# A change to a kernel

A Trainium2 kernel in Tile. Each change is traced through the code before it is run; then its result is given, and at the end why.

## The inputs

From the reference program:

~~~python
kernel_name = 'mk_gps_d2_gnn_r16_a771d1'
~~~

The reference program's inputs, by name, type and shape:

~~~text
x: float32 [625, 1024]
src: int32 [20000]
dst: int32 [20000]
edge_type_8: int32 [20000]
L0_gnn_weight: float32 [8, 1024, 1024]
L0_gnn_root: float32 [1024, 1024]
L0_gnn_bias: float32 [1024]
L0_gnn_w_gate: float32 [2048, 1024]
L0_gnn_b_gate: float32 [1024]
L0_mix_Wq: float32 [1024, 1024]
L0_mix_bq: float32 [1024]
L0_mix_Wk: float32 [1024, 1024]
L0_mix_bk: float32 [1024]
L0_mix_Wv: float32 [1024, 1024]
L0_mix_bv: float32 [1024]
L0_mix_Wo: float32 [1024, 1024]
L0_mix_bo: float32 [1024]
L0_ffn_q_nw: float32 [255, 1024]
L0_ffn_q_nb: float32 [255]
L0_ffn_q_w1: float32 [256, 1024, 16]
L0_ffn_q_b1: float32 [256, 16]
L0_ffn_q_w2: float32 [256, 16, 1024]
L0_ffn_q_b2: float32 [256, 1024]
L0_ffn_k_nw: float32 [255, 1024]
L0_ffn_k_nb: float32 [255]
L0_ffn_k_w1: float32 [256, 1024, 16]
L0_ffn_k_b1: float32 [256, 16]
L0_ffn_k_w2: float32 [256, 16, 1024]
L0_ffn_k_b2: float32 [256, 1024]
L0_ffn_v_nw: float32 [255, 1024]
L0_ffn_v_nb: float32 [255]
L0_ffn_v_w1: float32 [256, 1024, 16]
L0_ffn_v_b1: float32 [256, 16]
L0_ffn_v_w2: float32 [256, 16, 1024]
L0_ffn_v_b2: float32 [256, 1024]
L0_ffn_f_nw: float32 [255, 1024]
L0_ffn_f_nb: float32 [255]
L0_ffn_f_w1: float32 [256, 1024, 16]
L0_ffn_f_b1: float32 [256, 16]
L0_ffn_f_w2: float32 [256, 16, 1024]
L0_ffn_f_b2: float32 [256, 1024]
L1_gnn_W: float32 [1024, 1024]
L1_gnn_b: float32 [1024]
L1_mix_Wq: float32 [1024, 1024]
L1_mix_bq: float32 [1024]
L1_mix_Wk: float32 [1024, 1024]
L1_mix_bk: float32 [1024]
L1_mix_Wv: float32 [1024, 1024]
L1_mix_bv: float32 [1024]
L1_mix_Wo: float32 [1024, 1024]
L1_mix_bo: float32 [1024]
L1_ffn_index_b: int32 [128]
L1_ffn_index_t: int32 [128]
L1_ffn_sw1: float32 [512, 1024]
L1_ffn_sb1: float32 [512]
L1_ffn_sw2: float32 [512, 1024]
L1_ffn_sb2: float32 [512]
L1_ffn_sw3: float32 [1024, 512]
L1_ffn_sb3: float32 [1024]
L1_ffn_s_ln_g: float32 [512]
L1_ffn_s_ln_b: float32 [512]
L1_ffn_sg_w: float32 [1, 1024]
L1_ffn_sg_b: float32 [1]
L1_ffn_eg_w: float32 [8, 1024]
L1_ffn_eg_b: float32 [8]
L1_ffn_exp_bias: float32 [8]
L1_ffn_ew1: float32 [8, 512, 1024]
L1_ffn_eb1: float32 [8, 512]
L1_ffn_ew2: float32 [8, 512, 1024]
L1_ffn_eb2: float32 [8, 512]
L1_ffn_ew3: float32 [8, 1024, 512]
L1_ffn_eb3: float32 [8, 1024]
L1_ffn_sel_ln_g: float32 [512]
L1_ffn_sel_ln_b: float32 [512]
~~~

## The kernel

This version passes the check below. Parts that the changes do not touch are left out, as marked.

~~~python
from contextlib import ExitStack, contextmanager
import concourse.bass as bass
import concourse.tile as tile
from concourse import mybir
from concourse._compat import with_exitstack
F32 = mybir.dt.float32
F16 = mybir.dt.float16
I32 = mybir.dt.int32
AF = mybir.ActivationFunctionType
OP = mybir.AluOpType
AX = mybir.AxisListType.X
PSUM = bass.MemoryType.PSUM
ENG = mybir.EngineType
P = 128
N = 625
NP = 640
D = 1024
KC = 8
TT = 5
LAST = N - 4 * P
SX = 1024.0
SW = 1024.0
NE = 20000
EC = 157
NG = 40
CAP = 5
NS = NG * CAP
FAR = float(1 << 20)
WIN = 64
OW = 688
SPLIT = ((0, 512), (512, N))
PASSES = ((0, 0), (1, 0), (0, 1))
def rows(t):
    return P if t < TT - 1 else LAST
def windows():
    out = []
    for sb in range(TT):
        rate = NE * rows(sb) / N / 8.0
        w = []
        for ch in range(CAP):
            u = [(P * c + s * 5.0 * (P * c) ** 0.5) / rate for c, s in ((ch, -1), (ch + 1, 1))]
            lo, hi = (int(N * min(max(v, 0.0), 1.0) ** 2) for v in u)
            w.append((min(lo, N - P) // 4 * 4, N if u[1] >= 1.0 or ch == CAP - 1 else (hi + 4) // 4 * 4))
        out.append(w)
# ... lines 45 to 47 left out
class Net:
    def __init__(self, ctx, tc, I, out, dump=None, upto=99):
        self.ctx, self.tc, self.nc, self.I, self.out = ctx, tc, tc.nc, I, out
        self.dump = dump or {}
        self.upto = upto
    def pools(self):
# ... lines 54 to 61 left out
        self.psA = ctx.enter_context(tc.tile_pool(name="psA", bufs=4, space=PSUM))
        self.psB = ctx.enter_context(tc.tile_pool(name="psB", bufs=2, space=PSUM))
        self.big = ctx.enter_context(tc.tile_pool(name="big", bufs=1))
    def slot(self, tag, shape, dt, name, bufs=None):
        return self.big.tile(shape, dt, tag=tag, name=name, **({} if bufs is None else {"bufs": bufs}))
    def kb4(self, shape, dt, name):
        return self.x4.tile(shape, dt, tag="x4", name=name)
    def row_tile(self, t, name):
        x = self.kb4([P, D], F32, f"{name}{t}")
# ... lines 71 to 77 left out
    def pb(self, name):
        return self.psB.tile([P, D], F32, tag="psB", name=name)
    def drows(self, name):
        return self.dram.tile([NP, D], F32, name=name)
    def iota(self, shape, pattern, base, mul, dt, name, pool=None):
        t = (pool or self.const).tile(shape, dt, tag=name, name=name)
# ... lines 84 to 93 stand in the diff
            try:
                next(gen)
            except StopIteration as e:
                return e.value
    @contextmanager
    def after(self, *ins):
        with ExitStack() as st:
            for i in ins:
                st.enter_context(self.tc.issue_after(i.ins))
            yield
    def consts(self):
        nc, c = self.nc, self.const
        self.jp = self.w([P, P], F32, "jp")
        nc.gpsimd.iota(self.jp, pattern=[[1, P]], base=0, channel_multiplier=-1,
                       allow_small_or_imprecise_dtypes=True)
        self.lidi = self.iota([P, 32], [[128, 32]], 0, 1, I32, "lidi", self.big)
        self.lidp = self.iota([P, TT], [[P, TT]], 0, 1, I32, "lidp", self.big)
        self.lid2 = self.iota([P, 2], [[P, 2]], 0, 1, F32, "lid2", self.big)
        self.tok16 = self.iota([P, TT], [[P, TT]], 0, 1, F16, "tok16", self.big)
        self.ident = c.tile([P, P], F32, name="ident")
        nc.vector.tensor_scalar(self.ident, self.jp, 0.0, None, op0=OP.is_equal)
        self.tri = c.tile([P, P], F16, name="tri")
        nc.vector.tensor_scalar(self.tri, self.jp, 0.0, None, op0=OP.is_gt)
# ... lines 117 to 133 stand in the diff
            self.nc.tensor.transpose(ps[:n, k, :m], x[:m, k * n:(k + 1) * n], self.ident[:m, :m])
        return ps
    def tslot(self, tag, name):
        return self.slot(tag, [P, TT, 2, KC, P], F16, name)
    def lhs(self, xT, a, k, t):
        m = rows(t)
        return xT[:, t, a, k, :m] if len(xT.shape) == 5 else xT[:, a, k, t * P:t * P + m]
    def mm_cols(self, ps, w, xT, a, k, part, start, stop):
        n0, n1 = SPLIT[part]
        out = ps[:, n0:n1]
        if len(xT.shape) == 4:
            x = xT[:, a, k, n0:n1]
        elif part == 0:
# ... lines 147 to 150 left out
    def to_T(self, xT, x, t, scale):
        m = rows(t)
        ps = self.transpose(x, m)
        return self.split(xT[:, t, 0, :, :m], xT[:, t, 1, :, :m], ps[:, :, :m], scale)
    def acc_n(self, ps, pairs, t, nk=KC, part=(True, True)):
        m = rows(t)
        n = len(pairs) * nk * 3
        i = 0
# ... lines 159 to 166 stand in the diff
        for half in range(2):
            w = self.w_half(ap, half, scale, name, nk // 2)
            for t in range(TT):
                ps = self.pa(f"pn_{name}_{half}_{t}")
                self.acc_n(ps, [(xT, w)], t, nk)
                i = evac(ps, t, half)
                if fill:
                    with self.after(*([i] if i is not None else [])):
# ... lines 175 to 185 stand in the diff
                ps = self.pa(f"pr_{name}_{half}_{t}")
                self.acc_n(ps, [(xT, w[half])], t)
                i = evac(ps, t, half)
                with self.after(i):
                    if half == 1:
                        now()
                    if fill:
                        fill.pop(0)()
        for f in fill:
            f()
    def prod_t(self, xT, ap, evac, scale=SW, name="w"):
        nc = self.nc
        for half in range(2):
            w = self.w_half(ap, half, scale, name)
# ... lines 200 to 218 left out
        nc.vector.tensor_scalar(y.bitcast(I32), v.bitcast(I32), 1, None, op0=OP.arith_shift_right)
# ... lines 220 to 241 left out
        nc.vector.tensor_scalar(y.bitcast(I32), v.bitcast(I32), 1, None, op0=OP.arith_shift_right)
# ... lines 243 to 260 left out
    def mix(self, xT, alloc_x, pre, mode, swq, first=None, fill=((), ()), done=None):
        nc = self.nc
        kN = self.slot("t3", [P, TT, D], F32, pre + "kN")
        bk = self.slot("t4", [P, 2, D], F32, pre + "bkb")
        bk, bo = bk[:, 0], bk[:, 1]
        if first is None:
            self.bcast(pre + "bk", out=bk)
        sq = 1.0 / (SX * swq)
        def ev_k(ps, t, half):
# ... lines 270 to 272 left out
            nc.vector.scalar_tensor_tensor(u[:m], ps[:m], sq, bk[:m, c], op0=OP.mult, op1=OP.add)
            e = self.w([P, 512], F32, "ke")
            nc.vector.tensor_scalar(e[:m], u[:m], 0.0, None, op0=OP.min)
            nc.scalar.activation(e[:m], e[:m], AF.Exp)
            return nc.vector.scalar_tensor_tensor(kN[:m, t, c], u[:m], 0.0, e[:m], op0=OP.max, op1=OP.add)
# ... lines 278 to 289 stand in the diff
        def ev_v(ps, t, half):
            m = rows(t)
            return nc.vector.scalar_tensor_tensor(vN[:m, t, half * 4:half * 4 + 4, :128],
                                                  ps[:m].rearrange("p (a b) -> p a b", b=P), 1.0 / (SX * SW),
                                                  bv[:m, halfs(half)].rearrange("p (a b) -> p a b", b=P),
                                                  op0=OP.mult, op1=OP.add)
        self.prod_n(xT, self.I[pre + "Wv"], ev_v, SW, "v", fill=fill[1])
        bd = self.slot("t6", [P, KC, 130], F32, pre + "bd")
        nc.vector.memset(bd, 0.0)
        for h in range(KC):
            ps = self.pa(f"kv{h}")
# ... lines 301 to 308 left out
        qT = self.slot("t3", [P, KC, N], F32, pre + "qT")
# ... lines 310 to 340 left out
        X = alloc_x()
        if first is None:
            bo = self.bcast(pre + "bo")
            nc.gpsimd.tensor_tensor(X, X, bo[:, None, :].to_broadcast([P, TT, D]), op=OP.add)
        self.prod_n(oT, self.I[pre + "Wo"], self.add_n(X, 1.0 / (64.0 * SW)), SW, "o",
                    fill=[] if done is None else [lambda: None] * TT + [lambda t=t: done(X, t) for t in range(TT)])
        return X
    def sort_edges(self):
        nc, tc, c = self.nc, self.tc, self.big
        ws = self.slot("t5", [P, 5120], I32, "sortws")
# ... lines 351 to 354 left out
        fill = self.w([P, NS], I32, "fill")
# ... lines 356 to 373 left out
        base = r[10].bitcast(F32)
        nc.vector.tensor_scalar(base, g, NG - 0.5, FAR, op0=OP.is_gt, op1=OP.mult)
        nc.vector.scalar_tensor_tensor(base, g, float(CAP), base, op0=OP.mult, op1=OP.add)
        yield
        oh = ws[:, 12 * EC:12 * EC + EC * NG // 2].bitcast(F16).rearrange("p (a b) -> p a b", b=NG)
# ... lines 379 to 393 left out
        rk = r[9].bitcast(F32)
        addr = c.tile([P, EC], I32, tag="c2", name="addr")
        steps = [(c0, min(c0 + 24, EC)) for c0 in range(0, EC, 24)]
        def before(i):
            c0, c1 = steps[i]
            mm = []
# ... lines 400 to 405 left out
        mm = before(0)
        prev = []
# ... lines 408 to 442 left out
        nc.vector.tensor_reduce(self.e_max, rk, op=OP.max, axis=AX)
# ... lines 444 to 470 left out
        self.ioh = self.iota([P, NP], [[1, NP]], 0, 0, F16, "ioh", c)
# ... lines 472 to 535 left out
        ps = self.pa("any" + name)
# ... lines 537 to 541 left out
    def prod_slow(self, xT, ap, evac, scale, name):
        for half in range(2):
            for t in range(TT):
                ps = self.pa("slow")
                for q in range(4):
                    raw = self.kb4([P, 2, 512], F32, "sraw")
                    self.nc.sync.dma_start(raw, ap[half, :, 2 * q:2 * q + 2, :])
                    hl = self.kb4([P, 2, 2, 512], F16, "shl")
# ... lines 550 to 556 left out
    def rgcn_all(self, U, urd, xnd, most, xT, xTd):
        nc, tc = self.nc, self.tc
        with tc.If(most > 0):
            for t in range(TT):
                nc.sync.dma_start(U[:, t, :], urd[t * P:t * P + P, :])
            ws = self.kb4([P, 6, EC], I32, "eall")
# ... lines 563 to 624 left out
    def gnn0(self, xT, xN, X, xnd, ready, done):
# ... lines 626 to 635 left out
        self.ring = self.slot("t3", [P, 3, TT, N], F16, "aring")
# ... lines 637 to 640 left out
        def part():
# ... lines 642 to 654 left out
        def last():
# ... lines 656 to 660 left out
            most.append(self.any_over(mx[:, 0:1], 0.5, "edges"))
            for t in range(TT):
                a = self.w([P, N], F32, "af")
                nc.scalar.activation(a, self.atot[:, t], AF.Copy)
                nc.scalar.dma_start(self.atd[:, t * N:(t + 1) * N], a)
            x2 = self.tslot("t3", "xT2")
            nc.scalar.dma_start(x2.rearrange("p t a k n -> p (t a k n)"), xTd)
            most.append(x2)
        self.rgcn(xN, U, A, last)
        most, xT = most
        gate = lambda half: (self.w_half(self.I["L0_gate_x"], half, 256.0, "gx"),
# ... lines 672 to 678 stand in the diff
            self.to_T(uT, U[:, t], t, 256.0)
            d = U[:m, t]
            nc.scalar.activation(d, d, AF.Tanh)
            for a in range(2):
                nc.vector.scalar_tensor_tensor(d, xN[:m, a, t], -1.0 / SX, d, op0=OP.mult, op1=OP.add)
            e = self.kb4([P, D], F32, "ge")
            nc.gpsimd.tensor_tensor(e[:m], d, bg[:m], op=OP.mult)
            nc.gpsimd.tensor_tensor(X[:m, t], X[:m, t], e[:m], op=OP.add)
        def begin(t, half):
            ps = self.pa(f"gate{half}_{t}")
            self.acc_n(ps, [(xT, w[0])], t, part=(True, False))
            return ps
        def end(ps, t, half):
            m = rows(t)
            c = halfs(half)
            self.acc_n(ps, [(uT, w[1])], t, part=(False, True))
            e = self.w([P, 512], F32, "gz")
            nc.vector.scalar_tensor_tensor(e[:m], ps[:m], 2.0 ** -18, U[:m, t, c], op0=OP.mult, op1=OP.mult)
            return nc.vector.tensor_tensor(X[:m, t, c], X[:m, t, c], e[:m], op=OP.add)
        ps = []
        for t in range(TT):
            if t < 4:
                ps.append(begin(t, 0))
            turn(t)
        for t in range(TT):
            if t == 4:
                ps.append(begin(t, 0))
# ... lines 706 to 715 stand in the diff
        xN = self.slot("t2", [P, 2, TT, D], F16, "xN")
        xr = self.drows("xr")
        xnd = self.drows("xnd")
        def first(t, bo):
# ... lines 720 to 734 stand in the diff
            X = self.slot("t5", [P, TT, D], F32, "X")
            for t in range(TT):
                nc.scalar.dma_start(X[:, t, :], xr[t * P:t * P + P, :])
            return X
        X = self.mix(xT, alloc_x, "L0_mix_", 0, 256.0, first, ([lambda: None] * 3 + [step] * 7, [step] * 10))
        self.gnn0(xT, xN, X, xnd, ready, done)
        return X
    def leaf_consts(self):
        nc, big = self.nc, self.big
# ... lines 744 to 757 left out
        raw = self.kb4([P, 644], F32, "treeraw")
        nc.gpsimd.dma_start(raw, self.I["tree"])
        self.tree = big.tile([P, 2, 322], F16, name="tree")
# ... lines 761 to 769 left out
    def node_load(self, tree):
        raws = []
        for q in range(2):
            raws.append(self.kb4([P, 4, 255], F32, f"nr{q}{tree}"))
            self.nc.gpsimd.dma_start(raws[q], self.I[f"nw_{tree}"][:, 4 * q:4 * q + 4, :])
        return raws
    def node_split(self, raws, name, early):
        if early:
            hls = [(self.slot("t6", [P, 2, 6, 255], F16, "nwa" + name), 0, 6),
                   (self.slot("m2", [P, 2, 2, 255], F16, "nwb" + name, 2), 6, 8)]
        else:
            hls = [(self.kb4([P, 2, 4, 255], F16, f"nw{q}{name}"), 4 * q, 4 * q + 4) for q in range(2)]
        w = []
        for q in range(2):
            for hl, k0, k1 in hls:
                a, b = max(k0, 4 * q), min(k1, 4 * q + 4)
                if a < b:
                    self.split(hl[:, 0, a - k0:b - k0], hl[:, 1, a - k0:b - k0], raws[q][:, a - 4 * q:b - 4 * q], SW)
                    w += [(hl, k - k0) for k in range(a, b)]
        return w
    def decide(self, xT, tree, sx, name, w, last=None):
# ... lines 791 to 795 left out
        oh = self.w([P, 2, NP], F16, "ohT")
        ev = self.w([P, TT, 65], F16, "ev")
        for part, n0, n1, n2, t0, t1 in ((0, 0, 512, 512, 0, 4), (1, 512, N, NP, 4, 5)):
# ... lines 799 to 801 left out
            for j, m in ((0, P), (1, P - 1)):
                ps = self.pb(f"nd{name}{j}")
                i = 0
                for k in range(KC):
                    for a, b in PASSES:
                        hl, kk = w[k]
                        mm = self.mm_cols(ps[:m], hl[:, b, kk, j * P:j * P + m], xT, a, k, part, i == 0, i == 23)
# ... lines 809 to 833 left out
    def leaf_row(self, d, name):
        lrow = self.slot("m1", [P, 704], F16, "lrow_" + name, 3)
        self.nc.gpsimd.dma_start(lrow, bass.AP(tensor=d.tensor, offset=d.offset, ap=[[0, P], [1, 704]]))
# ... lines 837 to 844 left out
        ps = self.pb("perm" + name)
# ... lines 846 to 860 left out
    def route(self, xT, tree, sx, w, extra=None, last=None, ev=None, early=None):
        nc, big = self.nc, self.big
# ... lines 863 to 866 left out
        ps = self.pb("rank" + tree)
        pr = ps[:, :160].rearrange("p (t b) -> p t b", t=TT)
        po = ps[:, 160:192]
# ... lines 870 to 891 left out
        gi = big.tile([P, nx, TT], I32, name="gi_" + tree)
        for j in range(nx):
            if extra is not None and j == nx - 1:
                nc.vector.tensor_scalar(gi[:, j], pv[:, :, j], 255.0, None, op0=OP.min)
            else:
                last = nc.vector.tensor_copy(gi[:, j], pv[:, :, j])
        lrow = self.slot("m1", [P, 704], F16, "lrow_" + tree, 3)
# ... lines 899 to 907 left out
        return dict(tree=tree, gi=gi[:, 0], all=gi, lrow=lrow, offI=offI, pos=pos, over=over, lf=lf,
                    last=last, early=early, m=[])
# ... lines 910 to 931 left out
    def leaf_weights(self, W, b, r2, R):
# ... lines 933 to 935 left out
        r2 = self.wraw.tile([P, D], F32, tag="wraw", name="w2") if r2 is None else r2
        nc.sync.dma_start(r2, W[b, :, D:])
        late = [R["last"], R["lastg"]] if b < 8 else []
        s1 = self.wsp.tile([P, 2, KC, P], F16, tag="wsp", name="s1")
        with self.after(*(R["early"][0] if b < 4 else late)):
            self.split(s1[:, 0], s1[:, 1], r1, SW)
        s2 = self.wsp.tile([P, 2, KC, P], F16, tag="wsp", name="s2")
        s2f = s2.rearrange("p a k n -> p a (k n)")
        with self.after(*(R["early"][1] if b < 4 else late)):
            if b % 2 or b < 4:
                nc.scalar.activation(s2f[:, 0], r2, AF.Copy)
# ... lines 947 to 953 stand in the diff
        for k in range(0, KC, 2):
            nc.gpsimd.memset(O[:, k:k + 2], 0.0)
        b1 = self.b1[tree]
        W = self.I["leaf_" + tree]
        def first(b):
            s1, s2, mp = self.leaf_weights(W, b, raw2(b), R)
            off = nc.values_load(R["offI"][0:1, b:b + 1], engines=[ENG.DVE, ENG.Activation], min_val=0, max_val=N - 1,
                                 skip_runtime_bounds_check_because="a count of tokens before a block")
            xw = self.slot("m2", [P, 16, WIN], F16, "xw", 2)
            nc.vector.tensor_copy(xw, XsT[:, :, bass.ds(off, WIN)])
            ph = self.pa("ph")
            n = 0
            for k in range(KC):
                for a, c in PASSES:
                    mm = nc.tensor.matmul(ph[:, :WIN], s1[:, c, k, :], xw[:, 8 * a + k, :], start=n == 0, stop=n == 23)
                    n += 1
            hb = self.slot("m3", [P, WIN * 2], F32, "hb", 3)
            h = hb[:, :WIN]
            hs = hb[:, WIN:].bitcast(F16).rearrange("p (a n) -> p a n", a=2)
            ma = nc.scalar.activation(h, ph[:, :WIN], act, bias=b1[:, b:b + 1], scale=1.0 / (sx * SW))
            mv = nc.vector.scalar_tensor_tensor(h, R["lrow"][:, bass.ds(off, WIN)], self.lid[:, b:b + 1], h,
                                                op0=OP.is_equal, op1=OP.mult)
            R["m"].append((mp, mm, ma, mv))
            self.split(hs[:, 0], hs[:, 1], h, 64.0)
            return s2, hs, off
        def second(s2, hs, off):
            po = self.psA.tile([P, KC, WIN], F32, tag="psA", name="po")
# ... lines 981 to 987 stand in the diff
            if prev is not None:
                second(*prev)
            prev = cur
            with self.after(*R["m"][b]):
                while spent < budget:
                    c = next(fill, None)
                    if c is None:
                        break
                    spent += c
            spent -= budget
        second(*prev)
        if after is not None:
            after(O)
# ... lines 1001 to 1007 stand in the diff
        nc.vector.memset(O, 0.0)
        b1 = self.b1[tree]
        W = self.I["leaf_" + tree]
        with tc.For_i(0, 32) as b:
            bl = self.sm.tile([P, 2], F32, tag="blx", name="blx")
            nc.vector.tensor_copy(bl[:, 0:1], b1[:, bass.ds(b, 1)])
            nc.vector.tensor_copy(bl[:, 1:2], self.lid[:, bass.ds(b, 1)])
            Wb = W[bass.ds(b, 1)].rearrange("o p n -> (o p) n")
            r1 = self.kb4([P, KC, P], F32, "w1a")
            nc.sync.dma_start(r1, Wb[:, :D])
            s1 = self.kb4([P, 2, KC, P], F16, "s1a")
            self.split(s1[:, 0], s1[:, 1], r1, SW)
            r2 = self.kb4([P, KC, P], F32, "w2a")
            nc.sync.dma_start(r2, Wb[:, D:])
            s2 = self.kb4([P, 2, KC, P], F16, "s2a")
            self.split(s2[:, 0], s2[:, 1], r2, 1.0)
            ph = self.pb("pha")
            n = 0
            for k in range(KC):
                for a, c in PASSES:
                    for part in range(2):
                        self.mm_cols(ph, s1[:, c, k, :], xT, a, k, part, n == 0, n == 23)
                    n += 1
            h = self.w([P, N], F32, "hall")
            nc.scalar.activation(h, ph[:, :N], act, bias=bl[:, 0:1], scale=1.0 / (sx * SW))
            nc.vector.scalar_tensor_tensor(h, lrow[:, :N], bl[:, 1:2], h, op0=OP.is_equal, op1=OP.mult)
            hs = self.w([P, 2, N], F16, "hsall")
            self.split(hs[:, 0], hs[:, 1], h, 64.0)
            for k in range(KC):
                po = self.pb("poa")
# ... lines 1038 to 1044 stand in the diff
        raws = []
        for h in range(2):
            raws.append(self.kb4([P, D], F32, f"b2r{h}{tree}"))
            self.nc.gpsimd.dma_start(raws[h], self.I["b2_" + tree][h * P:(h + 1) * P, :])
        return raws
    def bias_parts(self, raws, lrow):
        nc = self.nc
        b2s, ohs = [], []
        for h in range(2):
            hl = self.kb4([P, 2, D], F16, f"b2s{h}")
            self.split(hl[:, 0], hl[:, 1], raws[h], 256.0)
            b2s.append(hl)
            oh = self.w([P, NP], F16, f"b2oh{h}")
# ... lines 1058 to 1060 left out
    def leaf_T(self, raws, lrow, O):
        nc = self.nc
        qT = O.bitcast(F16).rearrange("p k (a n) -> p a k n", a=2)[:, :, :, :N]
        b2s, ohs = self.bias_parts(raws, lrow)
        yield 1500
        for k in range(KC):
            ps = self.pb(f"b2p{k}")
            n = 0
            for h in range(2):
                for a in range(2):
                    for n0, n1 in SPLIT:
                        nc.tensor.matmul(ps[:, n0:n1], b2s[h][:, a, k * P:(k + 1) * P], ohs[h][:, n0:n1],
# ... lines 1073 to 1080 stand in the diff
        nc = self.nc
        b2s, ohs = self.bias_parts(raws, lrow)
        yield 1500
        for t in range(TT):
            ps = self.pb(f"ln{t}")
            c = slice(t * P, t * P + P)
            for h in range(2):
                n = 0
                for j in range(2):
                    for a in range(2):
                        nc.tensor.matmul(ps[:, halfs(h)], ohs[j][:, c], b2s[j][:, a, halfs(h)],
                                         start=n == 0, stop=False)
                        n += 1
                for k in range(4 * h, 4 * h + 4):
                    nc.tensor.matmul(ps[:, k * P:(k + 1) * P], O[:, k, c], self.ident256, start=False,
                                     stop=k == 4 * h + 3)
                if h == 0:
                    yield 1800
            sink(ps, t)
            yield 1800
    def out_rows(self, ps, name):
        o = self.kb4([P, D], F32, name)
        self.nc.scalar.activation(o, ps, AF.Copy, scale=1.0 / 256.0)
        return o
    def rows_of(self, src, index, t, name, ret=False, x=None, bound=NP - 1):
        x = self.kb4([P, D], F32, f"{name}{t}") if x is None else x
        if index is None:
            i = self.nc.gpsimd.dma_start(x, src[t * P:t * P + P, :])
        else:
            i = self.nc.gpsimd.indirect_dma_start(
                out=x, out_offset=None, in_=src, in_offset=bass.IndirectOffsetOnAxis(ap=index[:, t:t + 1], axis=0),
                bounds_check=bound, oob_is_err=False)
        return (x, i) if ret else x
    def put_rows(self, dst, index, t, x, prev, bound=NP - 1):
        i = self.nc.gpsimd.indirect_dma_start(
            out=dst, out_offset=bass.IndirectOffsetOnAxis(ap=index[:, t:t + 1], axis=0),
            in_=x, in_offset=None, bounds_check=bound, oob_is_err=False)
        for p in prev:
            self.tc.declare_no_dep(i.ins, p.ins, reason="each token has its own row")
        prev.append(i)
    def scores(self, qT, kT, tag):
        nc = self.nc
        PT = self.slot(tag, [P, 2, TT, N], F16, "PT")
        ri = self.big.tile([P, TT], F32, tag="ri_att", name="ri_att")
# ... lines 1125 to 1135 left out
        prev = None
        for t in range(TT):
# ... lines 1138 to 1140 left out
            for k in range(KC):
# ... lines 1142 to 1146 left out
                if k == 4 and prev is not None:
                    turned(*prev)
# ... lines 1149 to 1152 left out
            pr = self.w([P, N], F32, "pr")
            nc.scalar.activation(pr[:m], ps[:m, :N], AF.Exp, bias=mx[:m, 0:1], scale=s, accum_out=mx[:m, 1:2])
            nc.vector.reciprocal(ri[:m, t:t + 1], mx[:m, 1:2])
            nc.vector.tensor_scalar(ri[:m, t:t + 1], ri[:m, t:t + 1], 2.0 ** -18, None, op0=OP.mult)
            prev = (t, pr)
# ... lines 1158 to 1185 stand in the diff
                i = 0
                for u in range(TT):
                    mu = rows(u)
                    for a, b in PASSES:
                        nc.tensor.matmul(ps[:m], PT[:mu, a, u, t * P:t * P + m], vN[:mu, b, u, c],
                                         start=i == 0, stop=i == 14)
                        i += 1
                nc.vector.scalar_tensor_tensor(y[:m, c], ps[:m], ri[:m, t:t + 1], y[:m, c], op0=OP.mult, op1=OP.add)
            if t < TT - 1 or index is None:
                self.to_T(yT, y, t, 256.0)
            nc.scalar.dma_start(yd[t * P:t * P + P, :], y)
# ... lines 1197 to 1202 stand in the diff
        with self.tc.If(over > 0):
            def to_xT():
                xT = self.tslot("t3", "xaT")
                for t in range(TT):
                    self.to_T(xT, self.rows_of(xfd, None, t, "xa"), t, SX)
                return xT
            def row(lf, name):
                d = self.dram.tile([768, 1], F16, name="la_" + name)
                nc.gpsimd.dma_start(d[:NP].rearrange("(s p) o -> p (s o)", p=P), lf)
                nc.gpsimd.dma_start(d[NP:], self.blank)
                return self.leaf_row(d, "a" + name)
            O, lr = {}, {}
# ... lines 1215 to 1221 stand in the diff
            lr["v"] = row(R["v"]["lf"], "v")
            O = self.leaves_all("v", xT, lr["v"], SX, AF.Relu, "t1")
            vN = spare.rearrange("p k n -> p (k n)").bitcast(F16)[:, :2 * TT * D]
            vN = vN.rearrange("p (a t n) -> p a t n", a=2, t=TT)
            self.drain(self.leaf_N(self.bias_load("v"), lr["v"], O,
                                   lambda ps, t: self.split(vN[:, 0, t], vN[:, 1, t], ps, 0.25)))
            yT, _ = self.attend(PT, ri, vN, None, xfd, x1d, yd, x2d, "t3")
            wf = self.node_split(self.node_load("f"), "fa", False)
            lr["f"] = row(self.leaf_value(self.drain(self.decide(yT, "f", 256.0, "fa", wf)), "fa"), "f")
            O = self.leaves_all("f", yT, lr["f"], 256.0, AF.Gelu, "t4")
            def sink(ps, t):
                o = self.out_rows(ps, "foa")
                x = self.rows_of(x2d, None, t, "x2a")
                nc.vector.tensor_tensor(x, x, o, op=OP.add)
                nc.gpsimd.dma_start(x2d[t * P:t * P + P, :], x)
            self.drain(self.leaf_N(self.bias_load("f"), lr["f"], O, sink))
            for t in range(TT):
                self.rows_of(x2d, self.ft, t, "", x=X[:, t])
            nc.vector.memset(spare, 0.0)
    def ffn0_ready(self):
        self.leaf_consts()
        self.xfd, self.x1d = self.drows("xfd"), self.drows("x1d")
        self.xfT = self.tslot("t2", "xfT")
        self.nwk = self.node_split(self.node_load("k"), "k", True)
    def ffn0_tile(self, X, t):
        nc = self.nc
# ... lines 1248 to 1261 stand in the diff
        self.gcn_table()
        self.drain(self.turn(k, g, SX, "t1"))
# ... lines 1264 to 1270 stand in the diff
            wv = self.node_load("v")
            q = R["q"] = yield from self.route(xT, "q", SX, w)
            ev = yield from self.decide(xT, "v", SX, "v", self.node_split(wv, "v", False))
            yield 1000
            R["v"] = yield from self.route(xT, "v", SX, None, (self.tok16,), ev=ev)
# ... lines 1276 to 1321 stand in the diff
        g = self.gather(f, yd)
        X = self.slot("t5", [P, TT, D], F32, "X1")
        b2 = self.slot("t1", [P, TT, D], F32, "b2_f")
        for t in range(TT):
            self.rows_of(x2d, f["gi"], t, "", x=X[:, t])
            self.rows_of(self.I["b2_f"], f["all"][:, 2], t, "", x=b2[:, t], bound=255)
        self.drain(self.turn(f, g, 256.0, "t4"))
        for n in "qvf":
            nc.vector.tensor_tensor(k["over"], k["over"], R[n]["over"], op=OP.max)
        over = self.any_over(k["over"], WIN + 0.5, "leaves")
        O = self.leaves(f, 256.0, AF.Gelu, "t2", rf, self.gcn_sort(X, b2), 1)
        self.w1 = [self.w_half(self.I["L1_gnn_W"], 0, SW, "gw")]
        self.ffn_all(over, R, xfd, x1d, yd, x2d, X, O)
        return X, O
    def fold(self, X, O, t):
        ps = self.pb(f"ft{t}")
# ... lines 1338 to 1340 left out
    def gcn_table(self):
        nc, big = self.nc, self.big
        ws = self.slot("t4", [P, 5504], F32, "gcnws")
# ... lines 1344 to 1364 left out
    def gcn_sort(self, X, b2):
        nc, big = self.nc, self.big
        self.posd = self.dram.tile([NP, 1], I32, name="posd")
        prev = []
# ... lines 1369 to 1376 left out
        ws = self.slot("t1", [P, 3, TT, NP], F16, "gsort")
# ... lines 1378 to 1406 left out
    def gcn(self, xT, X, pre):
# ... lines 1408 to 1421 left out
        for half in range(2):
# ... lines 1423 to 1434 left out
        with self.tc.If(most > 0):
            hfd, rtd = self.drows("hfd"), self.drows("rtd")
            prev = []
# ... lines 1438 to 1477 left out
        xT = self.tslot("t1", "xT1")
# ... lines 1479 to 1499 left out
        for half in range(2):
# ... lines 1501 to 1510 left out
        ps = self.transpose(z, nk=4)
        self.split(ezT[:, 0], ezT[:, 1], ps, 256.0)
    def expert_w3(self, eid, hl=None):
# ... lines 1514 to 1521 left out
        for half in range(2):
# ... lines 1523 to 1527 left out
        nc, big = self.nc, self.big
# ... lines 1529 to 1563 left out
        nc, big = self.nc, self.big
# ... lines 1565 to 1613 left out
        m8 = big.tile([P, 8, 8], F32, tag="ioh", name="m8")
# ... lines 1615 to 1641 left out
    def moe(self, X):
        nc, tc, big = self.nc, self.tc, self.big
        SZ = 256.0
        xT, idx = self.xmT, self.midx
# ... lines 1646 to 1673 left out
        gate = self.moe_gate(eT, eb12, eb3)
# ... lines 1675 to 1685 left out
        for t in range(TT):
# ... lines 1687 to 1689 left out
            if t == 0:
                ei, top1, wts, sel = self.drain(gate)
# ... lines 1692 to 1702 left out
        so = self.slot("t2", [P, TT, D], F32, "so")
# ... lines 1704 to 1749 left out
    def finish(self, X, index=None):
        prev = []
# ... lines 1752 to 1757 left out
    def build(self):
        self.pools()
        self.consts()
        X = self.layer0(self.ffn0_ready, self.ffn0_tile)
        if self.upto == 0:
            return self.finish(X=X)
        X, O = self.ffn0()
# ... lines 1765 to 1768 left out
        X = self.layer1(X, O)
# ... lines 1770 to 1819 left out
    tree = np.zeros((2, P, 322), np.float32)
# ... lines 1821 to 1836 left out
def kernel(**inputs):
# ... lines 1838 to 1844 left out
    I, feed = {}, {}
    for name, a in arrays.items():
        feed[f"in_{name}_dram"] = a
        I[name] = nc.dram_tensor(f"in_{name}_dram", a.shape, _mybir.dt.from_np(a.dtype), kind="ExternalInput").ap()
# ... lines 1849 to 1853 left out
~~~

## The check

Each version is built for the chip and then run in the instruction-level simulator with its race detector on. The run must end, and the outputs must be finite and agree with the reference within bounds. A version can fail by a data race, a semaphore race, a deadlock, NaN or inf, wrong values, a read of memory that it has not written, or a refusal by the build. The simulator fills memory that was never written with NaN and refuses most reads of bytes that still belong to an earlier tile. Tile gives a tile its slot at its first write; tiles of one tag take their slots in the order in which the code first writes them, while other ready work may be reordered; a deadlock over slots is found when the kernel is built.

## Change 1, to the kernel above

~~~diff
--- before.py
+++ after.py
@@ -84,10 +84,11 @@
         self.nc.gpsimd.iota(t, pattern=pattern, base=base, channel_multiplier=mul,
                             allow_small_or_imprecise_dtypes=True)
         return t
-    def bcast(self, name, width=D, off=0, out=None):
+    def bcast(self, name, width=D, out=None, eng=None):
         t = self.kb4([P, width], F32, "b_" + name) if out is None else out
         src = self.I[name]
-        self.nc.scalar.dma_start(t, bass.AP(tensor=src.tensor, offset=src.offset + off, ap=[[0, P], [1, width]]))
+        eng = self.nc.scalar if eng is None else eng
+        self.bmark = eng.dma_start(t, bass.AP(tensor=src.tensor, offset=src.offset, ap=[[0, P], [1, width]]))
         return t
     def drain(self, gen):
         while True:
@@ -117,17 +118,21 @@
         self.one = c.tile([P, P], F16, name="one")
         nc.vector.memset(self.one, 1.0)
     def split(self, hi, lo, src, scale):
-        self.nc.scalar.activation(hi, src, AF.Copy, scale=scale)
+        self.hi = self.nc.scalar.activation(hi, src, AF.Copy, scale=scale)
         return self.nc.vector.scalar_tensor_tensor(lo, src, scale, hi, op0=OP.mult, op1=OP.subtract)
-    def split_w(self, ap, half, q, scale, name, hl=None):
+    def split_pool(self, hi, lo, src, scale):
+        self.nc.scalar.activation(src, src, AF.Copy, scale=scale)
+        self.nc.scalar.activation(hi, src, AF.Copy)
+        return self.nc.gpsimd.tensor_tensor(lo, src, hi, op=OP.subtract)
+    def split_w(self, ap, half, q, scale, name, hl=None, pool=False):
         raw = self.wraw.tile([P, 2, 512], F32, tag="wraw", name=f"r_{name}_{half}_{q}")
         self.nc.sync.dma_start(raw, ap[half, :, 2 * q:2 * q + 2, :])
         if hl is None:
             hl = self.wsp.tile([P, 2, 2, 512], F16, tag="wsp", name=f"s_{name}_{half}_{q}")
-        self.split(hl[:, 0], hl[:, 1], raw, scale)
+        (self.split_pool if pool else self.split)(hl[:, 0], hl[:, 1], raw, scale)
         return hl
-    def w_half(self, ap, half, scale=SW, name="w", nq=4, hl=None):
-        return [self.split_w(ap, half, q, scale, name, hl and hl[q]) for q in range(nq)]
+    def w_half(self, ap, half, scale=SW, name="w", nq=4, hl=None, pool=0):
+        return [self.split_w(ap, half, q, scale, name, hl and hl[q], q < pool) for q in range(nq)]
     def transpose(self, x, m=P, n=P, nk=KC):
         ps = self.psB.tile([P, nk, P], F32, tag="psB", name="tp")
         for k in range(nk):
@@ -159,8 +164,8 @@
         for xT, w in pairs:
             for k in range(nk):
                 for a, b in PASSES:
-                    self.nc.tensor.matmul(ps[:m], self.lhs(xT, a, k, t), w[k // 2][:, b, k % 2, :],
-                                          start=part[0] and i == 0, stop=part[1] and i == n - 1)
+                    self.mm = self.nc.tensor.matmul(ps[:m], self.lhs(xT, a, k, t), w[k // 2][:, b, k % 2, :],
+                                                    start=part[0] and i == 0, stop=part[1] and i == n - 1)
                     i += 1
     def prod_n(self, xT, ap, evac, scale=SW, name="w", nk=KC, fill=()):
         fill = list(fill)
@@ -175,11 +180,16 @@
                         fill.pop(0)()
         for f in fill:
             f()
-    def prod_rows(self, xT, ap, evac, pre, scale=SW, name="w", fill=(), w=()):
+    def prod_rows(self, xT, ap, evac, pre, scale=SW, name="w", fill=(), w=(), then=None, pool=4):
         fill = list(fill)
         i, late = pre(0)
-        with self.after(i):
-            w = list(w) + [self.w_half(ap, half, scale, name) for half in range(len(w), 2)]
+        with self.after(i, self.hi):
+            w = list(w)
+            if not w:
+                w.append(self.w_half(ap, 0, scale, name))
+            if then is not None:
+                then()
+            w.append(self.w_half(ap, 1, scale, name, pool=pool))
         for t in range(TT):
             now, late = late, pre(t + 1)[1] if t + 1 < TT else None
             for half in range(2):
@@ -278,12 +288,10 @@
         if first is None:
             self.prod_n(xT, self.I[pre + "Wk"], ev_k, swq, "k")
         else:
-            def head(t):
-                r = first(t, bo)
-                if t == 0:
-                    self.bcast(pre + "bk", out=bk)
-                return r
-            self.prod_rows(xT, self.I[pre + "Wk"], ev_k, head, swq, "k", fill[0])
+            def then():
+                self.bcast(pre + "bo", out=bo, eng=nc.sync)
+                self.bcast(pre + "bk", out=bk, eng=nc.sync)
+            self.prod_rows(xT, self.I[pre + "Wk"], ev_k, lambda t: first(t, bo), swq, "k", fill[0], (), then, 2)
         vN = self.slot("t4", [P, TT, KC, 130], F32, pre + "vN")
         bv = self.bcast(pre + "bv")
         nc.vector.memset(vN[:, :, :, 128:130], 1.0)
@@ -672,7 +680,8 @@
                              self.w_half(self.I["L0_gate_u"], half, 1024.0, "gu"))
         w = gate(0)
         self.rgcn_all(U, urd, xnd, most, xT, xTd)
-        bg = self.bcast("L0_gnn_b_gate")
+        bg = self.bcast("L0_gnn_b_gate", eng=nc.sync)
+        bmark = self.bmark
         uT = self.tslot("t1", "uT")
         def turn(t):
             m = rows(t)
@@ -706,10 +715,16 @@
             i = end(ps[t], t, 0)
         with self.after(i):
             ready()
-        w = gate(1)
-        for t in range(TT):
-            end(begin(t, 1), t, 1)
-            done(X, t)
+        with self.after(bmark):
+            w = gate(1)
+        late = None
+        for t in range(TT):
+            p1 = begin(t, 1)
+            if late is not None:
+                with self.after(self.mm):
+                    late()
+            end(p1, t, 1)
+            late = done(X, t)
     def layer0(self, ready, done):
         nc = self.nc
         xT = self.tslot("t1", "xT")
@@ -720,15 +735,15 @@
             x = self.kb4([P, D], F32, f"x{t}")
             nc.sync.dma_start(x, self.I["x"][t * P:t * P + P, :])
             xf = self.kb4([P, D], F32, f"xf{t}")
-            if t == 0:
-                self.bcast("L0_mix_bo", out=bo)
             self.ln_tile(x, xf, t)
             i = self.to_T(xT, xf, t, SX)
-            nc.gpsimd.tensor_tensor(x, x, xf, op=OP.add)
-            nc.gpsimd.tensor_tensor(x, x, bo, op=OP.add)
-            nc.scalar.dma_start(xr[t * P:t * P + P, :], x)
-            nc.scalar.dma_start(xnd[t * P:t * P + P, :], xf)
-            return i, lambda: self.split(xN[:, 0, t], xN[:, 1, t], xf, SX)
+            def late():
+                self.split(xN[:, 0, t], xN[:, 1, t], xf, SX)
+                nc.gpsimd.dma_start(xnd[t * P:t * P + P, :], xf)
+                nc.gpsimd.tensor_tensor(x, x, xf, op=OP.add)
+                nc.gpsimd.tensor_tensor(x, x, bo, op=OP.add)
+                nc.gpsimd.dma_start(xr[t * P:t * P + P, :], x)
+            return i, late
         sort = self.sort_edges()
         step = lambda: next(sort, None)
         def alloc_x():
@@ -947,7 +962,7 @@
             else:
                 nc.vector.tensor_copy(s2f[:, 0], r2)
             return s1, s2, nc.gpsimd.tensor_tensor(s2f[:, 1], r2, s2f[:, 0], op=OP.subtract)
-    def leaves(self, R, sx, act, otag, raw2=None, fill=(), budget=0, after=None):
+    def leaves(self, R, sx, act, otag, raw2=None, fill=(), budget=0, after=None, so=1.0):
         nc, tc, big = self.nc, self.tc, self.big
         tree, XsT = R["tree"], R["XsT"]
         O = self.slot(otag, [P, KC, OW], F32, "O_" + tree)
@@ -981,7 +996,7 @@
             for k in range(KC):
                 for n, (a, c) in enumerate(PASSES):
                     nc.tensor.matmul(po[:, k, :], s2[:, c, k, :], hs[:, a, :], start=n == 0, stop=n == 2)
-            nc.scalar.activation(O[:, :, bass.ds(off, WIN)], po, AF.Copy, scale=1.0 / 64.0)
+            nc.scalar.activation(O[:, :, bass.ds(off, WIN)], po, AF.Copy, scale=so / 64.0)
         prev, spent, fill = None, 0, iter(fill)
         for b in range(32):
             cur = first(b)
@@ -1001,7 +1016,7 @@
         for _ in fill:
             pass
         return O
-    def leaves_all(self, tree, xT, lrow, sx, act, O):
+    def leaves_all(self, tree, xT, lrow, sx, act, O, so=1.0):
         nc, tc = self.nc, self.tc
         if isinstance(O, str):
             O = self.slot(O, [P, KC, OW], F32, "Oall_" + tree)
@@ -1038,7 +1053,7 @@
                 for n, (a, c) in enumerate(PASSES):
                     for n0, n1 in SPLIT:
                         nc.tensor.matmul(po[:, n0:n1], s2[:, c, k, :], hs[:, a, n0:n1], start=n == 0, stop=n == 2)
-                nc.vector.scalar_tensor_tensor(O[:, k, :N], po[:, :N], 1.0 / 64.0, O[:, k, :N],
+                nc.vector.scalar_tensor_tensor(O[:, k, :N], po[:, :N], so / 64.0, O[:, k, :N],
                                                op0=OP.mult, op1=OP.add)
         return O
     def bias_load(self, tree):
@@ -1073,8 +1088,9 @@
                                          start=n == 0, stop=n == 3)
                     n += 1
             f = self.w([P, N], F32, "lT")
-            nc.vector.scalar_tensor_tensor(f, ps[:, :N], 1.0 / 256.0, O[:, k, :N], op0=OP.mult, op1=OP.add)
-            self.split(qT[:, 0, k], qT[:, 1, k], f, 64.0)
+            nc.vector.scalar_tensor_tensor(f, ps[:, :N], 64.0 / 256.0, O[:, k, :N], op0=OP.mult, op1=OP.add)
+            nc.scalar.activation(qT[:, 0, k], f, AF.Copy)
+            (nc.gpsimd if k % 2 else nc.vector).tensor_tensor(qT[:, 1, k], f, qT[:, 0, k], op=OP.subtract)
             yield 1050
         return qT
     def leaf_N(self, raws, lrow, O, sink):
@@ -1158,28 +1174,50 @@
         turned(*prev)
         yield 1100
         return PT, ri
+    def resort(self, PT, to, tag):
+        nc = self.nc
+        ws = self.slot(tag, [P, 5504], F32, "PTv")
+        Q = ws[:, :TT * N].bitcast(F16).rearrange("p (a t n) -> p a t n", a=2, t=TT)
+        oh = self.slot("t6", [P, TT, NP], F16, "ohkv")
+        for t in range(TT):
+            nc.vector.tensor_scalar(oh[:, t], self.ioh, to[:, t:t + 1], None, op0=OP.is_equal)
+        yield 2000
+        for s in range(TT):
+            m = rows(s)
+            for a in range(2):
+                ps = self.pb(f"rs{s}{a}")
+                for t in range(TT):
+                    mt = rows(t)
+                    for n0, n1 in SPLIT:
+                        nc.tensor.matmul(ps[:m, n0:n1], oh[:mt, t, s * P:s * P + m], PT[:mt, a, t, n0:n1],
+                                         start=t == 0, stop=t == TT - 1)
+                if a == 0:
+                    nc.scalar.activation(Q[:m, a, s], ps[:m, :N], AF.Copy)
+                else:
+                    nc.vector.tensor_copy(Q[:m, a, s], ps[:m, :N])
+                yield 1200
+        return Q, [ws[:, 2944 + D * i:2944 + D * (i + 1)] for i in range(2)]
     def values(self, b2, O, tag):
         nc = self.nc
         vN = self.slot(tag, [P, 2, TT, D], F16, "vNa")
         for t in range(TT):
             f = b2[t]
-            nc.scalar.activation(f, f, AF.Copy, scale=64.0)
             for half in range(2):
                 c = halfs(half)
                 ps = self.pa(f"vt{t}{half}")
                 for k in range(4):
                     nc.tensor.transpose(ps[:, k * P:(k + 1) * P], O[:, 4 * half + k, t * P:t * P + P], self.ident)
-                nc.vector.scalar_tensor_tensor(f[:, c], ps, 64.0, f[:, c], op0=OP.mult, op1=OP.add)
+                nc.vector.scalar_tensor_tensor(f[:, c], f[:, c], 64.0, ps, op0=OP.mult, op1=OP.add)
             nc.scalar.activation(vN[:, 0, t], f, AF.Copy)
             eng = nc.gpsimd if t % 2 else nc.vector
             eng.tensor_tensor(vN[:, 1, t], f, vN[:, 0, t], op=OP.subtract)
         return vN
-    def attend(self, PT, ri, vN, index, xfd, x1d, yd, x2d, ytag):
+    def attend(self, PT, ri, vN, index, xfd, x1d, yd, x2d, ytag, ys=(), then=None):
         nc = self.nc
         yT = self.tslot(ytag, "yT")
         for t in range(TT):
             m = rows(t)
-            y = self.rows_of(xfd, index, t, "y")
+            y = ys[t] if t < len(ys) else self.rows_of(xfd, index, t, "y")
             for half in range(2):
                 c = halfs(half)
                 ps = self.pa(f"pv{t}{half}")
@@ -1197,6 +1235,8 @@
             x = self.rows_of(x1d, index, t, "x1")
             nc.gpsimd.tensor_tensor(x, x, y, op=OP.add)
             nc.gpsimd.dma_start(x2d[t * P:t * P + P, :], x)
+            if then is not None:
+                then(t)
         return yT, y
     def ffn_all(self, over, R, xfd, x1d, yd, x2d, X, spare):
         nc = self.nc
@@ -1215,7 +1255,7 @@
             xT = to_xT()
             for tree, tag in (("k", "t1"), ("q", spare)):
                 lr[tree] = row(R[tree]["lf"], tree)
-                O[tree] = self.leaves_all(tree, xT, lr[tree], SX, AF.Relu, tag)
+                O[tree] = self.leaves_all(tree, xT, lr[tree], SX, AF.Relu, tag, 64.0)
             kT = self.drain(self.leaf_T(self.bias_load("k"), lr["k"], O["k"]))
             qT = self.drain(self.leaf_T(self.bias_load("q"), lr["q"], O["q"]))
             PT, ri = self.drain(self.scores(qT, kT, "t4"))
@@ -1248,14 +1288,13 @@
         x = self.kb4([P, D], F32, f"lx{t}")
         self.ln_ln_tile(X[:, t], x, t)
         nc.scalar.dma_start(self.xfd[t * P:t * P + P, :], x)
-        if t < TT - 1:
-            self.to_T(self.xfT, x, t, SX)
+        nc.scalar.dma_start(self.x1d[t * P:t * P + P, :], X[:, t])
         self.xlast = x
-        nc.scalar.dma_start(self.x1d[t * P:t * P + P, :], X[:, t])
+        return lambda: self.to_T(self.xfT, x, t, SX)
     def ffn0(self):
         nc = self.nc
         xfd, x1d, xT, w = self.xfd, self.x1d, self.xfT, self.nwk
-        kd, yd, x2d = (self.drows(n) for n in ("kd", "yd", "x2d"))
+        yd, x2d = self.drows("yd"), self.drows("x2d")
         R = {}
         k = R["k"] = self.drain(self.route(xT, "k", SX, w, None, self.xlast))
         g = self.gather(k, xfd)
@@ -1264,7 +1303,8 @@
         wq = self.node_load("q")
         def ring(tag, name):
             r = self.slot(tag, [P, 5, D], F32, "ring_" + name)
-            return lambda b: r[:, b % 5]
+            return lambda b, base=0: r[:, (base + b) % 5]
+        rk = ring("t3", "kqv")
         def fill_k():
             yield 4000
             w = self.node_split(wq, "q", False)
@@ -1276,46 +1316,41 @@
             g = self.gather(q, xfd)
             yield 6000
             yield from self.turn(q, g, SX, "t5")
-        O_k = self.leaves(k, SX, AF.Relu, "t4", ring("t3", "k"), fill_k(), 1600)
+        O_k = self.leaves(k, SX, AF.Relu, "t4", rk, fill_k(), 1800, so=64.0)
         q, v = R["q"], R["v"]
         def fill_q():
             raws = self.bias_load("k")
-            kv = self.big.tile([P, TT], I32, name="kv")
+            kv = self.big.tile([P, TT], F32, name="kv")
             pv, _ = yield from self.permute(k["pos"], self.as_cols(v["pos"]), "kv")
             nc.vector.tensor_copy(kv, pv[:, :, 0])
+            R["kv"] = kv
             yield 4000
-            prev = []
-            yield from self.leaf_N(raws, k["lrow"], O_k, lambda ps, t: self.put_rows(
-                kd, kv, t, self.out_rows(ps, f"ko{t}"), prev))
+            R["kT"] = yield from self.leaf_T(raws, k["lrow"], O_k)
             g = self.gather(v, xfd)
             yield 6000
             yield from self.turn(v, g, SX, "t2")
-        O_q = self.leaves(q, SX, AF.Relu, "t1", ring("t3", "q"), fill_q(), 1400)
+            R["b2q"] = self.bias_load("q")
+        O_q = self.leaves(q, SX, AF.Relu, "t1", lambda b: rk(b, 32), fill_q(), 1700, so=64.0)
         def fill_v():
-            r = [self.rows_of(kd, None, t, "kr", x=self.slot("t6", [P, D], F32, "kr4") if t == TT - 1 else None)
-                 for t in range(TT)]
-            kT = self.tslot("t4", "kT")
-            yield 6000
-            for t in range(TT):
-                self.to_T(kT, r[t], t, 64.0)
-                yield 1800
-            raws = self.bias_load("q")
-            yield 6000
-            qT = yield from self.leaf_T(raws, q["lrow"], O_q)
-            R["PT"] = yield from self.scores(qT, kT, "t3")
-        rv = ring("t3", "v")
+            yield 3000
+            qT = yield from self.leaf_T(R["b2q"], q["lrow"], O_q)
+            PT, ri = yield from self.scores(qT, R["kT"], "t3")
+            PT, y = yield from self.resort(PT, R["kv"], "t4")
+            R["PT"] = PT, ri, [self.rows_of(xfd, q["gi"], t, "", x=y[t]) for t in range(2)]
         def end_v(O):
             b2 = []
             for t in range(TT):
                 x = self.slot("t6", [P, D], F32, "b2v4") if t == TT - 1 else None
                 b2.append(self.rows_of(self.I["b2_v"], v["all"][:, 1], t, "b2v", x=x, bound=255))
             R["vN"] = self.values(b2, O, "t2")
-        self.leaves(v, SX, AF.Relu, "t5", lambda b: rv(b) if b < 12 else self.kb4([P, D], F32, "w2v"),
-                    fill_v(), 1700, end_v)
-        PT, ri = R["PT"]
-        w = self.node_load("f")
-        w = self.node_split(w, "f", True)
-        yT, last = self.attend(PT, ri, R["vN"], q["gi"], xfd, x1d, yd, x2d, "t1")
+        self.leaves(v, SX, AF.Relu, "t5", lambda b: rk(b, 64) if b < 12 else self.kb4([P, D], F32, "w2v"),
+                    fill_v(), 2000, end_v, 64.0)
+        w = []
+        def then(t):
+            if t == 1:
+                w.extend(self.node_split(self.node_load("f"), "f", True))
+        PT, ri, y = R["PT"]
+        yT, last = self.attend(PT, ri, R["vN"], q["gi"], xfd, x1d, yd, x2d, "t1", y, then)
         rf = ring("t3", "f")
         f = R["f"] = self.drain(self.route(yT, "f", 256.0, w, (self.tok16, q["gi"]), last))
         self.ft = f["all"][:, 1]
~~~

### Trace

1. The diff, hunk by hunk.
   - `bcast` gains an engine, drops `off`, and keeps `bmark`.
   - `split` keeps `self.hi`. `split_pool` is new: ACT scales raw in place, ACT casts, and the Pool engine subtracts.
   - `acc_n` keeps `self.mm`. `prod_rows` gains `then` and `pool`.
   - `mix` loads `bo` and `bk` (tag t4) through `then`.
   - `gnn0` delays `to_T` by one tile. `first` moves the residual work into `late`.
   - `leaves`/`leaves_all` gain `so`. `leaf_T` works on O already scaled by 64.
   - `resort` is new (tags t4 "PTv", t6 "ohkv", psB). `values` folds its scale. `attend` gains `ys` and `then`.
   - `ffn0` uses one ring in t3 for k, q and v, keeps kT inside O_k (t4), makes `kv` F32, and takes PT and two y rows from `resort`.

2. `split_pool`: `activation(src, src, scale)`, `activation(hi, src)`, then Pool `lo = src - hi`. All operands are in SBUF and none is in PSUM. The raw tile holds scale*src before the subtraction, so lo is the same quantity as in `split`. This closes.

3. `prod_rows` reads `self.hi` after `pre(0)`. `first(0)` calls `to_T`, which calls `split`, so the name exists. `bo` is first read by `late()` of tile 0, called as `now()` in the t loop at half 1. `then()` has already issued the load of `bo` by that point. `ev_k` reads `bk` from the first product on, also after `then()`.

4. `late` closes over x, xf and t of its own call of `first`, so each tile keeps its own values. The `xnd` store of xf precedes the adds, and those adds write x only. It is in order.

5. `gnn0`: `late = done(X, t)` and the next trip calls it. The lambda of t=4 is never called. The old code also skipped `to_T` when `t < TT - 1` was false, and `self.xlast` is handed to `route` for that tile. The four others run at t=1..4. `self.mm` is set by `begin` just before. This closes.

6. Scales. With so=64, O holds 64*value. `leaf_T` adds `64/256*ps`, where ps carries 256 times b2, giving 64*(value+b2), and hi/lo follow without a scale. In `values`, f = 64*b2 + transpose(64*O), as before. The fallback passes 64.0 for k and q. For v it keeps 1.0 and uses `leaf_N` with `ident256` and 0.25, so its scale is unchanged. Tree f keeps so=1. Consistent.

7. The `leaf_T` output is `O.bitcast(F16)`, with a stride of 688 halves. For each k, f is formed from `O[:, k, :N]` before `qT[:, 0, k]` and `qT[:, 1, k]` overwrite that same row k. No other row is touched, so kT can live in t4.

8. Does PT (t3) take the ring's slot before b=11 has used the ring? Fill costs before `scores` are 3000+1500+8*1050 = 12900. Trips: b=0 leaves 1000, b=1 leaves 500, b=2 leaves 600, b=3 700, b=4 800, b=5 900 (k=7 done). `scores` starts at b=6. PT is first written by `turned`, called in row t=1 at k=4. `first(11)` precedes the fill of b=11, so PT's write is safe if 22000 has been spent by then, which is 9100 inside `scores`. The yields of `scores` are left out, so this cannot be settled from the printed lines.

9. Does ohkv (t6) finish before `end_v` writes b2v4 (t6)? Total is 12900 + scores + 2000 + 10*1200, against 32*2000 = 64000. This leaves 37100 for `scores`. Its yields are unprinted, so it stays open too.

10. `resort`, one-hot. `kv` is F32 copied from `pv[:, :, 0]`; `ioh` is F16, with integers to 639 exact. The matmul puts row t of PT at partition to[t] of block s. Padding rows are left out by `:mt`. Each psB output is split at 512, so each matmul stays in one bank. Partitions `:m` are written and read. Fine.

11. `resort`, layout in ws. `ws` is [P, 5504] F32. `Q = ws[:, :TT*N]` takes words 0 to 5*625 = 3125. As F16 that is 6250 elements, equal to 2*5*625, so Q is full with no gap. The returned rows are `ws[:, 2944 + D*i:2944 + D*(i+1)]`: i=0 is 2944..3968, i=1 is 3968..4992. Do they avoid Q? 2944 is below 3125. The rows overlap Q in words 2944..3124, F16 elements 5888..6249.

12. Which part of PT is that? Block a=1, t=4 starts at F16 element 3125+4*625 = 5625. Hence n from 5888-5625 = 263 to 624 of `Q[:, 1, 4]`, on all gathered partitions.

13. Order of the writes. `Q[:m, 1, 4]` is written by `tensor_copy` in the last trip s=4, a=1. Then `fill_v` runs `self.rows_of(xfd, q["gi"], t, "", x=y[t])` for t=0, an indirect DMA into words 2944..3968. Both are views of one tile, so Tile orders the gather after the copy. There is no race, and the gather lands last and destroys the low halves. Nothing rewrites Q afterwards; `attend` only updates y in place.

14. The read. `attend` multiplies `PT[:mu, a, u, t*P:t*P+m]` with (a,b) in PASSES, which includes (1,0). For u=4, mu=113, a=1 and t=2, columns 256..383 are read, of which 263 on are overwritten. t=3 and t=4 read only overwritten columns of this block. Tiles t=0 and t=1 read n below 256 and stay right.

15. What do the bytes hold? They are F32 values of y, normalised rows plus the attention result. Each word gives two F16s. The upper half of a value near 1, such as 0x3F80, is finite. The lower half is arbitrary mantissa bits; about one in 32 has exponent 31, which F16 takes as inf or NaN. Across 113 partitions and 362 elements each, about 181 low halves per partition, hundreds of such patterns occur. A contraction over 113 partitions with vN makes almost every affected output row inf or NaN, written to y by `scalar_tensor_tensor`.

16. The result goes to yd, x2d and yT, and so to the outputs. Even if every pattern were finite, lo entries of order one to thousands would replace small residues and the values would be wrong.

17. Remaining places. `ohkv` takes 6400 bytes per partition, as `ohp` of `permute` in t6 already does, so the slot does not grow. In `attend`, `then` at t=1 loads node weights into t6 and m2, after `ohkv` and b2v4 are read. These close.

18. Forecast: the overlap of y[0] with the low part of the resorted PT holds on every schedule that builds. The slot orders of steps 8 and 9 are only possible faults. Non-finite numbers should appear in attention rows from t=2 on; merely wrong values come second.

Verdict before the run: it produces NaN or inf (chance of passing: 4 in 100).

### Result

The version produced NaN or inf.

~~~text
NonfiniteError: the PE array's copy of I-19207's weights has 233 nan elements, 1.610896017699115%
~~~

## Trying a fix

Steps 11 to 15 found this fault. The message's 233 elements at 1.6109% give 14464 weights, or 113 x 128, the shape of `PT[:mu, 1, 4, ...]` at t=2 or t=3. A repair must start both `y` rows at or beyond word 3125 and end them by 5504.

~~~diff
--- before.py
+++ after.py
@@ -1197,5 +1197,5 @@
                     nc.vector.tensor_copy(Q[:m, a, s], ps[:m, :N])
                 yield 1200
-        return Q, [ws[:, 2944 + D * i:2944 + D * (i + 1)] for i in range(2)]
+        return Q, [ws[:, 3200 + D * i:3200 + D * (i + 1)] for i in range(2)]
     def values(self, b2, O, tag):
         nc = self.nc
~~~

The two rows now take words 3200 to 5247 of `ws`, clear of Q's 0 to 3124 and inside 5504, so no tile grows and no slot order changes. The failing run was built and reached weights of this shape, which speaks against the slot faults of steps 8 and 9. The remaining risk is a wrong value or a race after `attend`, which the NaN would have hidden; it weighs little. Chance of passing: 92 in 100.

The patched version passed the check.

The run confirms that moving the rows was enough, at the input drawn; the patched version was not run on a chip. The patch cures the fault: it adds no ordering and gives up nothing of the change, since both rows stay in "PTv" and are still gathered early. The cause's "A repair must start both `y` rows at or beyond word 3125" is too strict: rows in tiles of their own, as `rows_of` gives when `x` is None, would also avoid Q.

## Why change 1 failed

The deciding rule is the code's own view arithmetic: two views of one tile share bytes wherever they name the same words on the same partitions, and ordering their writes only settles which one stays. A chip would compute with the same overwritten bytes, so it is harmed too. Before the change PT had its t3 slot without extra views, and each y row came from `kb4`, a tile of its own.

The trace in hindsight. Steps 11 to 14 decided it, and their counts hold. Step 15 is false in one phrase: "almost every affected output row inf or NaN". A column of PT here is either all low or all high halves of words, and the high halves are the top bits of ordinary F32 values and finite, so only 181 of the 362 affected rows can take NaN this way. Steps 8 and 9 left slot order open on unprinted yields of `scores`. The failing version was built, so no slot deadlock stopped it, and the patched version keeps those tags and budgets and passed, so neither step hid a fault that the check finds.

To carry over. When one workspace tile is carved into views, of one dtype or of several, compute the end of each view in the tile's own words and compare it with the next view's start. Where two views overlap, see which write lands last and whether the bytes that it replaces are still to be read.
